# A change to a kernel

A Trainium2 kernel in raw Bass. Each change is traced through the code before it is run; then its result is given, and at the end why.

## The inputs

The reference program's inputs, by name, type and shape:

~~~text
x: float32 [2, 2048, 512]
cond_512: float32 [2, 256]
itok_BxS_0_999: int32 [2, 2048]
itok_BxS_0_4: int32 [2, 2048]
cond_64: float32 [2, 64]
fside_Bx32_0: float32 [2, 32]
mask_BxS_ik0: int32 [2, 2048]
L0_cond_weight: float32 [512, 512]
L0_cond_bias: float32 [512]
L0_cond_affine_w: float32 [512, 256]
L0_cond_affine_b: float32 [512]
L0_attn_alpha: float32 [1, 1, 512]
L0_attn_fc_w: float32 [512, 512]
L0_attn_fc_b: float32 [512]
L0_attn_fc_r_w: float32 [512, 512]
L0_attn_fc_r_b: float32 [512]
L0_attn_fc_i_w: float32 [512, 512]
L0_attn_fc_i_b: float32 [512]
L0_attn_fc_gate_w: float32 [512, 512]
L0_attn_fc_gate_b: float32 [512]
L0_attn_norm_w: float32 [512]
L0_attn_norm2_w: float32 [512]
L0_attn_mlp_gate_w: float32 [1536, 512]
L0_attn_mlp_gate_b: float32 [1536]
L0_attn_mlp_fc_w: float32 [1536, 512]
L0_attn_mlp_fc_b: float32 [1536]
L0_attn_out_w: float32 [512, 1536]
L0_attn_out_b: float32 [512]
L0_cond2_pw_g: float32 [500, 512]
L0_cond2_pw_b: float32 [500, 512]
L0_cond2_cp_g: float32 [5, 512]
L0_cond2_cp_b: float32 [5, 512]
L0_cond2_tm_g: float32 [5, 512]
L0_cond2_tm_b: float32 [5, 512]
L0_cond2_ms_g: float32 [3, 512]
L0_cond2_ms_b: float32 [3, 512]
L0_cond2_mem_W1: float32 [256, 512]
L0_cond2_mem_b1: float32 [512]
L0_cond2_mem_W2: float32 [512, 512]
L0_cond2_mem_b2: float32 [512]
L0_cond2_mem_g: float32 [512]
L0_cond2_mem_be: float32 [512]
L0_cond2_noi_W1: float32 [64, 512]
L0_cond2_noi_b1: float32 [512]
L0_cond2_noi_W2: float32 [512, 512]
L0_cond2_noi_b2: float32 [512]
L0_cond2_noi_g: float32 [512]
L0_cond2_noi_be: float32 [512]
L0_cond2_res_W1: float32 [32, 512]
L0_cond2_res_b1: float32 [512]
L0_cond2_res_W2: float32 [512, 512]
L0_cond2_res_b2: float32 [512]
L0_cond2_res_g: float32 [512]
L0_cond2_res_be: float32 [512]
L0_cond2_int_W1: float32 [3072, 512]
L0_cond2_int_b1: float32 [512]
L0_cond2_int_W2: float32 [512, 512]
L0_cond2_int_b2: float32 [512]
L0_cond2_int_g: float32 [512]
L0_cond2_int_be: float32 [512]
L0_cond2_aw: float32 [6]
L0_ffn_rhs: float32 [512, 512]
~~~

## The kernel

This version passes the check below. Parts that the changes do not touch are left out, as marked.

~~~python
import concourse.bass as bass
from concourse import mybir
from contextlib import ExitStack
F32 = mybir.dt.float32
F32R = mybir.dt.float32r
BF16 = mybir.dt.bfloat16
I32 = mybir.dt.int32
ALU = mybir.AluOpType
ACT = mybir.ActivationFunctionType
AX = mybir.AxisListType
RMAX = bass.bass_isa.ReduceOp.max
P = 128
D = 512
KT = D // P
BATCH, SEQ = 2, 2048
TOK = BATCH * SEQ
BT = 512
NB = TOK // BT
BPB = SEQ // BT
TT = BT // P
# ... lines 21 to 39 left out
KB = 1024
O2, Z0, G1, F1, O1, F2, G2, XT_AT, O0 = (KB * n for n in (120, 162, 32, 48, 64, 80, 96, 112, 16))
HR_AT, HF_AT, Z1, PR_AT, RSTD_AT, F0, G0, GG_AT, PF_AT, SMALL_AT = (KB * n for n in (0, 136, 144, 152, 160, 170, 186, 202, 204, 206))
HALF = 8 * KB
# ... lines 44 to 67 left out
LEAD = [None] + [FIRST[u] - 11 for u in (1, 2, 3)]
SQUARES_AT = [None, LEAD[1] + 1, LEAD[2], LEAD[3]]
TILES = ((0, 1), (0, 0), (1, 1), (1, 0))
# ... lines 71 to 77 stand in the diff
            "mix0": 30, "mix1": 31, "mix2": 32, "mix3": 33, "low0": 34, "low2": 35, "low3": 37, "wx0": 41, "wx2": 43,
            "hidden0": 42, "hidden1": 43, "hidden2": 44, "hidden3": 46}
def o_after(n):
    return OB * (n // FT) + (OB if n % FT == FT - 1 else n % FT + 1)
def adaln_attn_ffn_kernel(nc, ins, out):
# ... lines 83 to 87 left out
    x1T_d = nc.dram_tensor("x1T_d", (D, TOK), F32, kind="Internal").ap().rearrange("(k p) t -> p k t", p=P)
    stats_d = nc.dram_tensor("x1_stats_d", (NB, 2 * TT, P), F32, kind="Internal").ap()
    ctx = ExitStack()
    with ctx:
        ps = [ctx.enter_context(nc.psum_tensor(f"bank{i}", [P, 512], F32)) for i in range(8)]
        vec = ctx.enter_context(nc.sbuf_tensor("vec_sb", [P, NVEC], F32))
        ident = ctx.enter_context(nc.sbuf_tensor("ident_sb", [P, P], F32))
# ... lines 95 to 100 left out
        def at(name, shape, where, dt=F32):
            return nc.alloc_sbuf_tensor_at(name, shape, dt, offset=base + where)
        def following(sems, marks):
            return mlp_half(nc, at, sems, marks, ps, vec, v, ident, ones_r, eps6, ins, xT, hs2_d, x1_d, x1T_d, stats_d, p_d, out_v)
# ... lines 105 to 126 left out
def attention_half(nc, at, block, following, ps, vec, v, ident, ones_r, eps6, ins, xT, hs2_d):
    sems = []
    mem = ExitStack()
    with mem:
        def sb(name, shape, dt=F32):
            return mem.enter_context(nc.sbuf_tensor(name, shape, dt))
# ... lines 133 to 135 left out
        with nc.sbuf_tensor("attn_stage", [P, 5, 2, KT, D], F32) as stage:
# ... lines 137 to 196 left out
        C, HS, R, I = ps[0:2], ps[2:4], ps[4:6], ps[6:8]
# ... lines 198 to 205 left out
        def _(sp):
            def load(b):
                if not (isinstance(b, int) and b == 0):
                    sp.wait_ge(x_low, KT * b)
                sp.dma_start(xin[:], xT[:, :, bass.ts(b, BT)]).then_inc(x_loaded, 16)
# ... lines 211 to 220 left out
            def store_hs2(b):
                sp.wait_ge(hs2_done, KT * (b + 1))
                sp.dma_start(hs2_d[:, :, bass.ts(b, BT)], u[:]).then_inc(hs2_stored, 16)
            def load_weights(n):
                sp.dma_start(raw[:, n], ins[names[n]].rearrange("(k p) o -> p k o", p=P)).then_inc(w_loaded[n], 16)
            def prepare():
# ... lines 227 to 236 left out
                sp.dma_start(ident[:], ins["ident"]).then_inc(s_ident, 16)
# ... lines 238 to 554 left out
        def _(dve):
# ... lines 556 to 601 left out
            def tile(b, q, m):
# ... lines 603 to 608 left out
                dve.scalar_tensor_tensor(out=u[:, m, :], in0=HS[m % 2][:], scalar=v("fc_b", m),
                                         in1=ti[:, m % 2, :], op0=ALU.add, op1=ALU.mult).then_inc(u_done, 1)
                dve.wait_ge(a_exp, KT * b + m + 1)
                dve.tensor_scalar(a[:, m, :], a[:, m, :], 1.0, None, ALU.min).then_inc(a_min, 1)
            def body(b, q, nxt, nxt2):
# ... lines 614 to 653 left out
                for m in range(KT):
# ... lines 655 to 658 left out
                    dve.tensor_tensor_scan(so[:, m, :], a[:, m, :], u[:, m, :], carry[:, m, :],
                                           ALU.mult, ALU.add).then_inc(scanned, 1)
# ... lines 661 to 676 left out
            def prepare():
# ... lines 678 to 702 left out
                for b in range(BATCH):
                    dve.scalar_tensor_tensor(out=sty[:, :, b], in0=pv[:, :, b], scalar=float(WD) ** -0.5,
                                             in1=v("affine_b"), op0=ALU.mult, op1=ALU.add).then_inc(s_sty, 1)
# ... lines 706 to 715 left out
                dve.tensor_scalar(small[:, 20:28], I[1][:, 0:8], 1e-8, None, ALU.add).then_inc(s_dem_in, 1)
# ... lines 717 to 737 left out
def mlp_half(nc, at, sems, att, ps, vec, v, ident, ones_r, eps6, ins, xT, hs2_d, x1_d, x1T_d, stats_d, p_d, out_v):
# ... lines 739 to 762 left out
    X, Y, Z = (ps[0], ps[4]), (ps[1], ps[5]), (ps[2], ps[3])
# ... lines 764 to 786 left out
    xt = at("x_columns", [P, KT, BT], XT_AT)
# ... lines 788 to 792 left out
    t_ps, t_evac, t_stored = sem("x1_tok_ps"), sem("x1_tok_evac"), sem("x1_tok_stored")
    x_loaded, x_stored = sem("xt_loaded"), sem("x1_stored")
# ... lines 795 to 802 stand in the diff
    OUT_W = (NG - 7, NG - 5, NG - 3)
    def hook_bank(j):
        return (ps[2:4] if j < 8 else ps[6:8])[(j + 1) % 2]
    def hooks_at(b, j, table):
        return [n for n, s in table.items() if s == FT * (b - LAST_FIRST) + j]
# ... lines 808 to 814 left out
    ffn = conditioned_ffn(nc, at, cleared, ps, vec, v, ident, ones_r, ins, x1_d, x1T_d, stats_d, xt, out_v)
# ... lines 816 to 827 left out
    def sync_program(sp):
        last_small, last_w1, last_c_rows, last_w2, last_slots, last_late_slots, last_early, last_run = ffn["sync"](sp, last_of)
        def load_pair(u):
            for n in range(2):
                sp.dma_start(z[:, n], hs2_d[:, :, bass.ts(2 * u + n, BT)]).then_inc(z_loaded[n], 16)
# ... lines 833 to 882 left out
        def load_hs2(b):
            sp.dma_start(zt[b % 2][:], hs2_d[:, :, bass.ts(b, BT)]).then_inc(zt_loaded[b % 2], 16)
        def body(b):
# ... lines 886 to 898 left out
            if b:
                sp.wait_ge(r1, KT * b)
                sp.dma_start(x1T_d[:, :, bass.ts(b - 1, BT)], xt[:]).then_inc(x_stored, 16)
                sp.wait_ge(x_stored, 16 * b)
                sp.wait_ge(t_ps, TT * b)
            sp.dma_start(xt[:], xT[:, :, bass.ts(b, BT)]).then_inc(x_loaded, 16)
# ... lines 905 to 910 left out
            if b:
                sp.wait_ge(t_evac, TT * b)
                sp.dma_start(x1_d[:, bass.ds(TT * (b - 1), TT), :], rows_of[b - 1][:]).then_inc(t_stored, 16)
# ... lines 914 to 924 left out
    def tensor_program(pe):
# ... lines 926 to 1007 left out
        def to_tokens(b, t):
            pe.wait_ge(r1, KT * (b + 1))
            if t >= 2:
                pe.wait_ge(t_evac, TT * b + t - 1)
            for k in range(KT):
                i = pe.transpose(ACC[b % 2][t % 2][:, k * P:(k + 1) * P], xt[:, k, t * P:(t + 1) * P], ident[:])
            i.then_inc(t_ps, 1)
        def body(b):
            for j in range(FT):
                project_out(b, j)
# ... lines 1018 to 1024 stand in the diff
                    last_early(n)
        def early():
            mean_square(0, 0)
# ... lines 1028 to 1035 left out
    def scalar_program(act):
# ... lines 1037 to 1045 left out
        def sum_high(u, n):
            act.wait_ge(sq_add, 3 * (2 * u + n + 1))
            act.activation(su[u % 2][n][:, 0, :], sq[u % 2][n][:, 0, :], ACT.Copy).then_inc(su_hi, 1)
# ... lines 1049 to 1054 left out
        def operand_high(u, o):
# ... lines 1056 to 1072 left out
            act.activation(hop[p][o][:, 0], src, ACT.Copy).then_inc(hop_hi, 1)
        def weights_high(k, n):
# ... lines 1075 to 1079 left out
            act.activation(wb[k][:, 0, A11:S1], raw[k][:, A11:S1], ACT.Copy).then_inc(w_hi[k], 1)
        def weight_sums_high(k, n):
            act.wait_ge(w_sum[k], 4 * (n + 1))
            act.activation(wb[k][:, 0, S1:NM], ws[k][:], ACT.Copy).then_inc(w_hi[k], 1)
        def load_tile(n):
# ... lines 1085 to 1095 left out
            act.dma_start(pt[n % NPT][:], p_d[:, j, bass.ts(b, BT)]).then_inc(p_loaded[n % NPT], 16)
        def tile_high(n):
# ... lines 1098 to 1100 left out
            act.activation(pr[n % NPR][:, 0, :], pt[n % NPT][:], ACT.Copy).then_inc(p_high, 1)
            if n and n + NPT - 1 < NT:
                load_tile(n + NPT - 1)
        def out_weights_high(n):
            act.wait_ge(o_loaded[n], 16)
            act.activation(ow[n][:, 0], oraw[n][:], ACT.Copy).then_inc(o_hi, 1)
# ... lines 1107 to 1179 left out
        def evacuate_rows(b, t):
            act.wait_ge(t_ps, TT * b + t + 1)
            act.wait_ge(t_stored, 16 * b)
            if b == NB - 2:
                act.wait_ge(o_ps, o_after(FT * (NB - 1) + KT - 1))
            act.activation(rows_of[b][:, t, :], ACC[b % 2][t % 2][:], ACT.Copy).then_inc(t_evac, 1)
        def body(b):
            for j in range(FT):
                n = FT * b + j
# ... lines 1189 to 1195 stand in the diff
            if m == -1:
                squares(0, 0)
# ... lines 1198 to 1230 left out
    def gpsimd_program(pool):
        def weight_sums(k, n):
# ... lines 1233 to 1236 left out
            pool.tensor_tensor(s1, a21, a22, ALU.add).then_inc(w_sum[k], 1)
# ... lines 1238 to 1273 left out
    def vector_program(dve):
        last_early, front, last_run = ffn["vector"](dve, last_of, hook_bank)
        def add_squares(u, n):
# ... lines 1277 to 1279 left out
            dve.tensor_tensor(s[:, 0, :], s[:, 0, :], s[:, 1, :], ALU.add).then_inc(sq_add, 1)
            dve.wait_ge(sq_done, KT * (i + 1))
            dve.tensor_tensor(s[:, 2, :], s[:, 2, :], s[:, 3, :], ALU.add).then_inc(sq_add, 1)
            dve.wait_ge(sq_add, 3 * i + 2)
            dve.tensor_tensor(s[:, 0, :], s[:, 0, :], s[:, 2, :], ALU.add).then_inc(sq_add, 1)
# ... lines 1285 to 1297 left out
        def operand_sums(u, part):
# ... lines 1299 to 1305 left out
            else:
                dve.wait_ge(t_sum, 4 * u + 2)
                dve.tensor_tensor(t[T2][:], t[T3][:], half(0, 0), ALU.add).then_inc(t_sum, 1)
# ... lines 1309 to 1368 left out
        def product_21(i):
# ... lines 1370 to 1375 left out
            dve.scalar_tensor_tensor(out=po(i)[3][:], in0=X[1][:], scalar=v(names[1], 2 * VISITS[i][2] + 1), in1=gl[3][:],
                                     op0=ALU.add, op1=ALU.mult).then_inc(p_end, 1)
        def sum_out(g, t):
            k, i = g % 2, g // 2
            r, copied, bank, n, added = ((3, u2, Y, 2, c12), (2, v1, Z, 0, c11), (7, v5, X, 1, c22))[t]
# ... lines 1381 to 1388 left out
            dve.tensor_tensor((gl, po(i))[k][t][:], bank[k][:], cp[k][n][:], ALU.add).then_inc(added, 1)
# ... lines 1390 to 1405 left out
        def add_hs2(b, ks):
            dve.wait_ge(x_loaded, 16 * (b + 1))
            dve.wait_ge(zt_loaded[b % 2], 16 * (b // 2 + 1))
            for k in ks:
                dve.scalar_tensor_tensor(out=xt[:, k, :], in0=zt[b % 2][:, k, :], scalar=v("out_b", k), in1=xt[:, k, :],
                                         op0=ALU.add, op1=ALU.add).then_inc(r2, 1)
        def add_out(b):
            for c in range(KT):
                dve.wait_ge(o_ps, OB * b + FT + c)
                dve.wait_ge(r2, KT * b + c + 1)
                dve.tensor_tensor(xt[:, c, :], ACC[b % 2][c][:], xt[:, c, :], ALU.add).then_inc(r1, 1)
# ... lines 1417 to 1478 left out
def conditioned_ffn(nc, at, cleared, ps, vec, v, ident, ones_r, ins, x1_d, x1T_d, stats_d, xt, out_v):
    def sem(name):
        return nc.alloc_semaphore(name)
    used = [RSTD_AT]
# ... lines 1483 to 1493 left out
    xn = at("xhat_columns", [P, KT, BT], PR_AT)
    tn = at("time_columns", [P, 2, BT], HR_AT + 12 * KB)
    spread = at("x_scale_shift", [P, 2, BT], HR_AT)
# ... lines 1497 to 1500 left out
    stat_rows = at("stat_rows", [P, P], HR_AT + 6 * KB + 512)
# ... lines 1502 to 1520 left out
    xs = at("x1_columns", [P, 2, BT], O0 + 12 * KB)
# ... lines 1522 to 1529 left out
    fence = small("fence", [P, 4])
    id_ms = at("id_scale", [P, TOK // P], used[0], I32)
# ... lines 1532 to 1537 stand in the diff
    wm = small("mix", [P, 6])
    tmp = small("prep_small", [P, 24])
    hidin = small("cond_hidden_in", [P, 3, KT, BATCH])
    c_st = small("cond_stats", [P, 8])
    c_mv = small("cond_mean_var", [P, 4])
    rs = small("rstds_and_shifts", [P, 3, 2, TT])
# ... lines 1544 to 1559 left out
    wx = at("mixed_w1", [P, KT, D], G1 + HALF)
# ... lines 1561 to 1567 left out
    XS, HS, US = 0, 1, 2
# ... lines 1569 to 1575 left out
    S = {n: sem("f_" + n) for n in names}
    gathered = (sem("f_gathered0"), sem("f_gathered1"))
    cp_rows = sem("f_cp_rows")
    stat_ps, stat_rows_done = sem("f_stats_turned"), sem("f_stat_rows")
    stats_stored, stats_loaded, xn_mul, xn_add = (sem("f_stats_stored"), sem("f_stats_loaded"), sem("f_xhat_columns_scaled"),
# ... lines 1581 to 1592 left out
    b16_done, tb_ps, tab_done = sem("p_b16_scaled"), sem("p_bias_ps"), sem("p_table_done")
    wx_done = sem("p_wx_done")
    xs_loaded, first_loaded = (sem("f_x_loaded0"), sem("f_x_loaded1")), sem("f_first_x_loaded")
# ... lines 1596 to 1601 left out
    c_zero = sem("p_columns_zeroed")
    q_turned = [sem(f"p_q_turned{t}") for t in range(TT)]
    setup, SETUP = sem("p_setup"), {"states": 1, "half": 2, "sum": 3, "ident": 4, "tripled": 5, "row": 6}
# ... lines 1605 to 1613 left out
    FRONT = {"h": "th", "t": "tt", "s": "ts"}
# ... lines 1615 to 1619 left out
    QT_STEP = [9, 9, 10, 11]
    ABS_AT, W2_AT, PEAK_AT = 5, 8, QT_AT
    ITEMS_AT = {2: (4, 5), 4: (6, 7), 6: (8, 9, 10, 11), 10: (12, 13, 14, 15)}
# ... lines 1623 to 1629 stand in the diff
        items.append((FRONT[o], k, {"h": ("op_low", NS, s, 0), "t": ("t_prod", KT, k, 0), "s": ("s_prod", KT, k, 0)}[o]))
    order = []
    for s in range(NS):
        for later in ITEMS_AT.get(s, ()):
            add_items(later)
            order.append(("item", len(items) - 1))
        order.append(("main", s))
        for t in range(TT):
            if s == QT_STEP[t]:
                items.append(("qt", t, ("qt_evac", TT, t, -1)))
                order.append(("item", len(items) - 1))
        if FF_AT <= s < FF_AT + TT:
            items.append(("ff", s - FF_AT, ("ff_evac", TT, s - FF_AT, -1)))
# ... lines 1643 to 1657 left out
    def source(b, s):
# ... lines 1659 to 1661 left out
        return {"h": lambda: bank("th", k)[:], "t": lambda: tn[:, k % 2], "s": lambda: xn[:, k]}[o]()
    def item_no(kind, k):
        return next(n for n, it in enumerate(items) if it[0:2] == (kind, k))
    def bank(kind, k):
        return next(bank_of[n] for n, it in enumerate(items) if it[0] == kind and it[1] == k)
    def x_columns(b, k):
        return xs_first[:, k - 2] if isinstance(b, int) and b == 0 and k >= 2 else xs[:, k % 2]
    def sync_program(sp, mlp):
        def load(b):
            sp.dma_start(x1t[:], x1_d[:, bass.ds(TT * b, TT), :]).then_inc(S["x1_loaded"], 16)
        def load_ids(b):
            for m in range(KT):
                for name, at_row, n in (("id5", 0, 2 * NCP), ("id3", 2 * NCP, 2 * NMS), ("batch_id", NOH, 2 * BATCH)):
# ... lines 1675 to 1689 stand in the diff
                sp.dma_start(spread[:, c, :], stats_d[b:b + 1, c * TT:(c + 1) * TT].rearrange("n t p -> n (t p)").partition_broadcast(P))\
                  .then_inc(stats_loaded, 16)
# ... lines 1692 to 1756 left out
        def late_slots():
            sp.wait_ge(vec_ps, 1)
# ... lines 1759 to 1770 stand in the diff
            sp.wait_ge(tab_zero, 1)
            load_stats(0)
# ... lines 1773 to 1777 left out
        def prepare():
# ... lines 1779 to 1783 left out
            sp.dma_start(x1T_d[:, :, bass.ts(NB - 1, BT)], xt[:]).then_inc(mlp["stored"], 16)
            sp.wait_ge(S["op_low"], XF)
            sp.wait_ge(xn_mul, KT)
# ... lines 1787 to 1799 left out
    def tensor_program(pe, mlp, bank_at):
        def wait_bank(b, n, prev, nxt):
            m = n - len(ring)
            if m < 0:
                if not (isinstance(b, int) and b == 0):
                    pe.wait_ge(S["z_low"], KT * b)
                elif n in FREED:
                    pe.wait_ge(mlp["tok_evac"], LAST_ROWS + FREED[n])
# ... lines 1808 to 1819 stand in the diff
                    return
                m -= len(ring)
# ... lines 1822 to 1825 left out
            name, per, i, o = items[m][2]
            pe.wait_ge(S[name], per * (b + o) + i + 1)
        def last_tokens(ts):
            pe.wait_ge(mlp["x1"], KT * NB)
            for t in ts:
                for k in range(KT):
                    i = pe.transpose(ring[2 + t % 2][:, k * P:(k + 1) * P], xt[:, k, t * P:(t + 1) * P], ident[:])
                i.then_inc(mlp["tokens"], 1)
        def turn_stats(b, n, prev):
            wait_bank(b - 1, n, prev, True)
            pe.wait_ge(S["x_rs"], 2 * (b + 1))
            pe.transpose(bank_of[n][0:2 * TT, 0:P], rs[:, XS].rearrange("p c t -> p (c t)"), ident[:]).then_inc(stat_ps, 1)
# ... lines 1838 to 1925 left out
        def second(b, turns, ending=False):
# ... lines 1927 to 1943 left out
            if isinstance(b, int) and b == 0:
                pe.wait_ge(rhs_q, KT)
        def body(b, q, prev, nxt):
            for what, n in order if prev else first_order:
# ... lines 1948 to 1954 stand in the diff
                    continue
                elif prev or items[n][0] not in ("qt", "ff"):
                    item(b, q, n, prev, nxt)
                elif items[n][0:2] == ("qt", 0):
                    peak_item(n, am[:, 0], absmax, KT - 1)
                elif items[n][0:2] == ("qt", 2):
                    peak_item(n, am[:, 1], peak_wide, 1)
                elif items[n][0:2] == ("qt", 3):
# ... lines 1963 to 1994 left out
        def early(j):
            bank = bank_at(j)
# ... lines 1997 to 2005 left out
            elif j == 5:
                pe.wait_ge(hrow, 1)
                for k in range(KT):
                    x = pe.transpose(bank[:, k * P:k * P + 3 * GROUP], hid_rows[0:3 * GROUP, k * P:(k + 1) * P],
                                     ident[0:3 * GROUP, 0:3 * GROUP])
                x.then_inc(hrow_ps, 1)
            elif j == 6:
                pe.wait_ge(hid_done, 3)
                pe.wait_ge(ld["mw2"], 48)
                for i in range(3):
                    for k in range(KT):
                        x = pe.matmul(bank[GROUP * k:GROUP * (k + 1), :], hid[:, i, k, :], mw2[i][:, k, :],
                                      start=i == 0, stop=i == 2, tile_position=(0, GROUP * k))
                x.then_inc(vec_ps, 1)
            elif j == 7:
                pe.wait_ge(setup, SETUP["sum"])
                pe.wait_ge(vrow, 1)
# ... lines 2023 to 2028 stand in the diff
                x.then_inc(vec_tr, 1)
            elif j == 9:
                pe.wait_ge(vec_done, 6)
                for i in range(3):
                    pe.wait_ge(ld[f"slot{2 + i}"], 16)
                    for k in range(KT):
                        x = pe.matmul(bank[GROUP * k:GROUP * (k + 1), :], c_col[:, i, k, :], raw[2 + i][:, k, :], start=i == 0,
                                      stop=i == 2, tile_position=(0, GROUP * k))
# ... lines 2037 to 2042 stand in the diff
                        x = pe.matmul(bank[GROUP * k:GROUP * (k + 1), :], b_col[:, n, k, :], raw[slot][:, k, :], start=n == 0,
                                      stop=n == 2, tile_position=(0, GROUP * k))
                x.then_inc(tb_ps, 1)
            elif j == 11:
                pe.wait_ge(brow, 2)
                pe.matmul(bank[0:GROUP, :], sel[:], hid_rows[:], start=True, stop=False)
                pe.matmul(bank[0:GROUP, :], sel[:], part_rows[:], start=False, stop=True).then_inc(brow_ps, 1)
# ... lines 2050 to 2067 left out
    def scalar_program(act, mlp, bank_at):
        def load_x(b, k):
            if k < 2:
                act.wait_ge(S["op_low"], NS * (b - 1) + k + 3)
                act.wait_ge(xn_mul, KT * (b - 1) + k + 3)
            else:
                act.wait_ge(S["op_low"], NS * b + k - 1)
                act.wait_ge(xn_mul, KT * b + k - 1)
            act.dma_start(xs[:, k % 2], x1T_d[:, k, bass.ts(b, BT)]).then_inc(xs_loaded[k % 2], 16)
        def x_high(b, k):
            if not (isinstance(b, int) and b == 0):
                act.wait_ge(xs_loaded[k % 2], 16 * (2 * b + k // 2))
                act.wait_ge(S["z_tile"], KT * b)
            elif k < 2:
                act.wait_ge(xs_loaded[k], 16)
            else:
                act.wait_ge(first_loaded, 32)
            act.activation(op[:, k, 0, :], x_columns(b, k), ACT.Copy).then_inc(S["op_high"], 1)
        def front_high(b, s):
# ... lines 2087 to 2089 left out
            act.activation(op[:, s % 4, 0, :], source(b, s), ACT.Copy).then_inc(S["op_high"], 1)
        def last_rows_out(ts):
            for t in ts:
                act.wait_ge(mlp["tokens"], LAST_ROWS + t + 1)
                act.activation(last_rows[:, t, :], ring[2 + t % 2][:], ACT.Copy).then_inc(mlp["tok_evac"], 1)
        def centre(which, b, t, src, dst, pre, done):
            act.wait_ge(S[pre + "_rs"], 2 * (b + 1))
            act.activation(dst, src, ACT.Identity, scale=rs[:, which, 0, t:t + 1],
                           bias=rs[:, which, 1, t:t + 1]).then_inc(S[done], 1)
        def x_centre(b, ts=range(TT)):
            act.wait_ge(S["h_gain"], TT * b)
            for t in ts:
                centre(XS, b, t, x1t[:, t, :], xh[:, t, :], "x", "xh_done")
        def h_centre(b, ts=range(TT)):
            for t in ts:
                centre(HS, b, t, hn[:, t, :], hn[:, t, :], "h", "hn_done")
        def u_centre(b, ts=range(TT)):
# ... lines 2107 to 2116 stand in the diff
                           bias=MAGIC).then_inc(S["q_mul"], 1)
        def q_cast(b, t, ending=False):
            act.wait_ge(S["q_clip"], TT * b + t + 1)
# ... lines 2120 to 2123 left out
            act.activation(qb[:, t % 2, :], ut[:, t, :], ACT.Copy, bias=-MAGIC).then_inc(S["q_cast"], 1)
        def q_evac(t):
            act.wait_ge(S["qt_ps"], t + 1)
            act.activation(qT[t][:].rearrange("p k t -> p (k t)"), END_QT[t % 2][:].bitcast(BF16)[:, 0:BT],
                           ACT.Copy).then_inc(S["qt_evac"], 1)
# ... lines 2129 to 2133 left out
        def rhs_add_magic(ks):
            for k in ks:
                act.wait_ge(rhs_mul, k + 1)
                act.activation(rraw[:, k, :], rraw[:, k, :], ACT.Copy, bias=MAGIC).then_inc(rhs_add, 1)
        def rhs_round(ks):
            act.wait_ge(mlp["stored"], 16 * NB)
            for k in ks:
                act.wait_ge(rhs_clipped, k + 1)
                act.activation(rq[:, k, :], rraw[:, k, :], ACT.Copy, bias=-MAGIC).then_inc(rhs_q, 1)
        def hidden(b):
            if isinstance(b, int) and b == 0:
                act.wait_ge(tab_done, 1)
                act.wait_ge(mlp["tok_stored"], 16 * NB)
            for m in range(KT):
# ... lines 2148 to 2152 left out
                act.activation(zr[:, 0, m, :], tf[:, m % 2, :], ACT.Copy).then_inc(S["z_high"], 1)
        def body(b, q, prev, nxt):
            for s in range(NS):
                if not prev and s in (2, 6):
# ... lines 2157 to 2165 stand in the diff
                if not prev and s == XC_AT:
                    x_centre(1)
# ... lines 2168 to 2175 left out
                if not prev and s == 3:
                    act.wait_ge(gain_loaded, 16)
                    act.activation(gain_hi[:], gain_raw[:], ACT.Copy).then_inc(gain_high, 1)
                if not prev and s == ABS_AT:
                    rhs_magnitude()
                if not prev and s == W2_AT:
                    act.wait_ge(ld["w2"], 16)
                    act.activation(w2[:, 0], w2raw[:], ACT.Copy).then_inc(w2_hi, 1)
                if not prev and s == PEAK_AT + 1:
                    act.wait_ge(peak_ps, 1)
                    for n in range(2):
                        act.wait_ge(rhs_scale, n + 1)
                        act.activation(am[:, 1 - n, :].rearrange("p (c j) -> p c j", c=KT),
                                       peak[:, n + 1].unsqueeze(2).broadcast_to([P, KT, P]), ACT.Copy).then_inc(peak_wide, 1)
                if not prev and s == PEAK_AT + 3:
                    act.wait_ge(peak_ps, 2)
                    act.activation(rsc[:], bank("qt", 2)[:], ACT.Copy).then_inc(peak_read, 1)
                if not prev and s == PEAK_AT + 4:
                    act.wait_ge(peak_ps, 3)
                    act.activation(am[:, 1, :], bank("qt", 3)[:], ACT.Copy).then_inc(peak_read, 1)
# ... lines 2196 to 2217 left out
        def last(b):
            c = b - 1
            def centre_of(t):
# ... lines 2221 to 2223 left out
                act.activation(ut[:, t, :], A[t][:], ACT.Identity, scale=rs[:, US, 0, t:t + 1],
                               bias=rs[:, US, 1, t:t + 1]).then_inc(S["u_norm"], 1)
# ... lines 2226 to 2234 left out
        def split_high(i):
            slot, n = SLOT[i]
            act.wait_ge(ld[f"slot{slot}"], 16)
            act.activation(w1[n][:, 0], raw[slot][:], ACT.Copy, scale=wm[:, slot:slot + 1]).then_inc(w_hi, 1)
        def early(j):
            bank = bank_at(j) if j in PE_HOOK else None
# ... lines 2241 to 2244 left out
            elif j == 4:
                act.wait_ge(hid_ps, 1)
                act.activation(hid_rows[0:3 * GROUP, :], bank[0:3 * GROUP, :], ACT.Copy).then_inc(hrow, 1)
# ... lines 2248 to 2252 left out
            elif j == 6:
                act.wait_ge(vec_ps, 1)
                act.activation(part_rows[:], bank[:], ACT.Copy).then_inc(vrow, 1)
            elif j == 8:
                act.wait_ge(soft, 5)
                split_high(0)
            elif j == 9:
                act.wait_ge(cst_ps, 1)
                act.activation(hid_rows[:], bank[:], ACT.Copy).then_inc(brow, 1)
            elif j == 10:
                split_high(1)
                act.wait_ge(tb_ps, 1)
                act.activation(part_rows[:], bank[:], ACT.Copy).then_inc(brow, 1)
            elif j == 11:
                act.wait_ge(brow_ps, 1)
                act.activation(hid_rows[0:GROUP], bank[0:GROUP, :], ACT.Copy).then_inc(brow, 1)
            elif j == "wx":
                for k in range(KT):
                    act.wait_ge(wx_done, 2 + k + 1)
                    act.activation(w1[0][:, 0, k], wx[:, k], ACT.Copy).then_inc(wx_hi, 1)
            elif j in ("centre0", "centre2"):
# ... lines 2274 to 2280 left out
        def prepare():
            act.wait_ge(brow, 3)
            act.activation(t_hi[0:NR], hid_rows[0:NR, :], ACT.Copy).then_inc(brow, 1)
# ... lines 2284 to 2290 left out
    def gpsimd_program(pool, mlp):
        FENCES = TT + 2
        def gather(b, t):
# ... lines 2294 to 2299 left out
            pool.indirect_dma_start(gb[:, t % 2, :], None, ins["pw_gb"][:],
                                    bass.IndirectOffsetOnAxis(ap=idx[:, t:t + 1], axis=0))\
                .then_inc(gathered[t % 2], 16)
        def gather_cp(b, t, rows_read=TT):
# ... lines 2304 to 2307 left out
                pool.tensor_tensor(fence[:, 3:4], mh4[:, 0:1], mh4[:, 0:1], ALU.mult).then_inc(S["g_fence"], 1)
            pool.indirect_dma_start(gc[:, t, :], None, ins["cp_rows"][:],
# ... lines 2310 to 2318 stand in the diff
            if not first:
                pool.wait_ge(xs_loaded[k % 2], 16 * (2 * b + k // 2))
                pool.wait_ge(S["op_low"], NS * (b - 1) + XF + KT + 2 * k + 2)
            elif k < 2:
                pool.wait_ge(xs_loaded[k], 16)
# ... lines 2324 to 2332 stand in the diff
            pool.wait_ge(S[done], 2 * b + 1)
            pool.tensor_tensor(rs[:, which, 1, :], rs[:, which, 1, :], rs[:, which, 0, :], ALU.mult).then_inc(S[done], 1)
        def h_rows(b):
            for t in range(TT):
# ... lines 2337 to 2341 left out
                pool.tensor_tensor(hn[:, t, :], hn[:, t, :], gb[:, t % 2, D:2 * D], ALU.add).then_inc(S["h_bias"], 1)
                if t + 2 < TT:
                    gather(b, t + 2)
                if isinstance(b, int) and b == 0 and t == 2:
# ... lines 2346 to 2356 left out
        def tail_gain(b):
            for t in range(TT):
# ... lines 2359 to 2361 left out
                pool.tensor_tensor(ut[:, t, :], ut[:, t, :], rows[:, 2, :], ALU.add).then_inc(S["u_bias"], 1)
        def tail_add(b, ts):
            for t in ts:
                pool.wait_ge(S["ff_evac"], TT * b + t + 1)
                pool.wait_ge(res_loaded[t % 2], 16 * (2 * b + t // 2 + 1))
                pool.tensor_tensor(ut[:, t, :], ut[:, t, :], xres[:, t % 2, :], ALU.add).then_inc(S["added"], 1)
# ... lines 2368 to 2403 left out
        def last(b):
            c = b - 1
            def scale_of(t):
                pool.wait_ge(S["u_ve"], 2 * c + 2 * (t + 1))
                pool.tensor_tensor(rs[:, US, 0, t:t + 1], rs[:, US, 0, t:t + 1], mh4[:, 0:1], ALU.pow).then_inc(S["u_rs"], 1)
# ... lines 2409 to 2411 left out
            def bias_of(t):
                pool.wait_ge(S["u_gain"], TT * c + t + 1)
                pool.tensor_tensor(ut[:, t, :], ut[:, t, :], rows[:, 2, :], ALU.add).then_inc(S["u_bias"], 1)
# ... lines 2415 to 2420 left out
    def vector_program(dve, mlp, bank_at):
# ... lines 2422 to 2433 left out
        def moments(which, b, src, ready, pre, free, tiles=range(TT)):
# ... lines 2435 to 2443 left out
            for t in range(TT):
                dve.bn_aggr(mv[:, which, t, :], st[:, which, t, :]).then_inc(S[pre + "_ag"], 1)
# ... lines 2446 to 2455 stand in the diff
            moments(XS, b, lambda t: x1t[:, t, :], ("x1_loaded", lambda t: 16 * (b + 1)), "x", ("xh_done", TT * b), tiles)
        def h_moments(b, tiles=range(TT)):
# ... lines 2458 to 2463 left out
        def gain_product(b, s):
            o, k = steps[s]
            dve.wait_ge(S[FRONT[o] + "_ps"], KT * b + k + 1)
            dve.wait_ge(xn_add, KT * b + k + 1)
            dve.tensor_tensor(source(b, s), xn[:, k], bank(FRONT[o], k)[:], ALU.mult).then_inc(S[o + "_prod"], 1)
        def gain_table():
            dve.wait_ge(gain_high, 1)
            dve.scalar_tensor_tensor(out=gains[:], in0=gain_hi[:].bitcast(F32), scalar=rowid[:, 2:3], in1=gain_raw[:],
                                     op0=ALU.mult, op1=ALU.add).then_inc(gain_done, 1)
        def front_low(b, s):
            dve.wait_ge(S["op_high"], NS * b + s + 1)
            dve.tensor_tensor(op[:, s % 4, 1, :], source(b, s), op[:, s % 4, 0, :].bitcast(F32), ALU.subtract).then_inc(S["op_low"], 1)
# ... lines 2476 to 2486 left out
        def take_u(b):
# ... lines 2488 to 2490 left out
            for t in range(TT):
# ... lines 2492 to 2494 left out
                dve.tensor_tensor(ut[:, t, :], A[t][:], rows[:, 0, :], ALU.add).then_inc(S["u_evac"], 1)
# ... lines 2496 to 2538 left out
        def first_steps():
# ... lines 2540 to 2546 left out
            front_low(0, 6)
            front_low(0, 7)
# ... lines 2549 to 2552 left out
            gain_product(0, 9)
            front_low(0, 8)
            front_low(0, 9)
# ... lines 2556 to 2568 stand in the diff
            h_moments(1, [1])
            split_second(0)
            gain_product(0, 12)
            gain_product(0, 13)
            front_low(0, 12)
            front_low(0, 13)
# ... lines 2575 to 2577 left out
            front_low(0, 14)
            h_moments(1, [3])
            front_low(0, 15)
# ... lines 2581 to 2601 left out
        def early(j):
            r6 = slice(0, 3 * BATCH)
            c_b2, c_g, c_be = (r[r6] for r in c_rows)
            if j == 0:
# ... lines 2606 to 2610 left out
                dve.tensor_copy(identb[:], ident[:]).then_inc(setup, 1)
            elif j == 1:
# ... lines 2613 to 2616 left out
                dve.tensor_tensor(id_row[:], id_row[:], id_ms[:], ALU.add).then_inc(setup, 1)
# ... lines 2618 to 2629 left out
            elif j == 5:
# ... lines 2631 to 2642 left out
                for b in range(BATCH):
                    dve.tensor_tensor(hidin[:, :, :, b], hid_p[:, :, :, b], b1, ALU.add).then_inc(hid_in, 1)
            elif j == 7:
                dve.wait_ge(vrow_ps, 1)
                dve.tensor_tensor(cv[r6], bank_at(j)[r6, :], c_b2, ALU.add).then_inc(c_chain, 1)
# ... lines 2648 to 2652 left out
                dve.tensor_scalar(c_mv[r6, 2:3], c_mv[r6, 1:2], 1e-5, None, ALU.add).then_inc(var_in, 1)
            elif j == "scaled":
                dve.wait_ge(var_rs, 1)
                dve.tensor_scalar(cv[r6], cv[r6], c_mv[r6, 0:1], c_mv[r6, 2:3], ALU.subtract, ALU.mult).then_inc(c_chain, 1)
                dve.wait_ge(c_chain, 4)
                dve.tensor_tensor(cv[r6], cv[r6], c_g, ALU.mult).then_inc(c_chain, 1)
# ... lines 2659 to 2665 stand in the diff
                    for part in range(2):
                        to = NOH + BATCH * part
                        dve.tensor_scalar(c_col[:, i, :, to:to + BATCH], vT[:, :, BATCH * i:BATCH * (i + 1)],
                                          wm[:, 2 + i:3 + i], None, ALU.mult).then_inc(vec_done, 1)
            elif j == "mix0":
                dve.wait_ge(cst_ps, 1)
                dve.tensor_scalar(wx[:], raw[2][:], wm[:, 2:3], None, ALU.mult).then_inc(wx_done, 1)
            elif j == "mix1":
                dve.wait_ge(wx_done, 1)
                dve.scalar_tensor_tensor(out=wx[:], in0=raw[3][:], scalar=wm[:, 3:4], in1=wx[:], op0=ALU.mult,
                                         op1=ALU.add).then_inc(wx_done, 1)
            elif j in ("mix2", "mix3"):
                dve.wait_ge(wx_done, 2)
                for k in ((0, 1) if j == "mix2" else (2, 3)):
                    dve.scalar_tensor_tensor(out=wx[:, k], in0=raw[4][:, k], scalar=wm[:, 4:5], in1=wx[:, k],
                                             op0=ALU.mult, op1=ALU.add).then_inc(wx_done, 1)
# ... lines 2682 to 2690 left out
        def mixed_low(k):
            dve.wait_ge(wx_hi, k + 1)
            dve.tensor_tensor(w1[0][:, 1, k], wx[:, k], w1[0][:, 0, k].bitcast(F32), ALU.subtract).then_inc(wx_lo, 1)
# ... lines 2694 to 2711 left out
        def split_low(slot, n, ks):
            dve.wait_ge(w_hi, n)
            dve.wait_ge(tb_ps, 1)
# ... lines 2715 to 2728 left out
        def rhs_peak():
            dve.wait_ge(peak_ps, 1)
            dve.tensor_reduce(peak[:, 0], bank("qt", 0)[:].rearrange("p (c j) -> p c j", c=KT), op=ALU.max,
                              axis=AX.X).then_inc(peak_read, 1)
            dve.wait_ge(peak_read, 1)
            dve.tensor_scalar(peak[:, 1], peak[:, 0], 1e-12, 1.0 / 127, ALU.max, ALU.mult).then_inc(rhs_scale, 1)
            dve.wait_ge(rhs_scale, 1)
            dve.reciprocal(peak[:, 2], peak[:, 1]).then_inc(rhs_scale, 1)
# ... lines 2737 to 2745 left out
        def last(b):
            c = b - 1
            def moments_of(t):
# ... lines 2749 to 2755 left out
                dve.tensor_scalar(rs[:, US, 0, t:t + 1], mv[:, US, t, 1:2], 1e-5, None, ALU.add).then_inc(S["u_ve"], 1)
                dve.tensor_scalar(rs[:, US, 1, t:t + 1], mv[:, US, t, 0:1], -1.0, None, ALU.mult).then_inc(S["u_ve"], 1)
# ... lines 2758 to 2760 left out
            def residual_of(t):
                dve.wait_ge(S["ff_evac"], TT * c + t + 1)
                dve.wait_ge(S["x1_loaded"], 16 * b)
                dve.tensor_tensor(ut[:, t, :], ut[:, t, :], x1t[:, t, :], ALU.add).then_inc(S["end_made"], 1)
# ... lines 2765 to 2861 left out
~~~

## The check

Each version is built for the chip and then run in the instruction-level simulator with its race detector on. The run must end, and the outputs must be finite and agree with the reference within bounds. A version can fail by a data race, a semaphore race, a deadlock, NaN or inf, wrong values, a read of memory that it has not written, or a refusal by the build. The simulator fills memory that was never written with NaN and refuses most reads of bytes that still belong to an earlier tile.

## Change 1, to the kernel above

~~~diff
--- before.py
+++ after.py
@@ -71,7 +71,7 @@
 OB = FT + KT - 1
 NT = NB * FT
 LAST_FIRST = NB - 4
-PE_HOOK = {4: 13, 5: 16, 6: 19, 7: 22, 8: 25, 9: 28, 10: 31, 11: 33}
+PE_HOOK = {4: 13, 5: 16, 6: 19, 7: 22, 8: 25, 9: 28, 10: 28, 11: 33}
 ACT_HOOK = {2: 9, 4: 15, 5: 18, 6: 21, 8: 27, 9: 30, 10: 33, 11: 35, "centre0": 36, "centre2": 37, "wx": 38,
             "high": 47}
 DVE_HOOK = {0: 3, 1: 6, "moments0": 7, "moments1": 8, "moments2": 11, "moments3": 12, 3: 13, 5: 18, 7: 24, "scaled": 25, 8: 27,
@@ -795,8 +795,8 @@
     zt_loaded = (sem("hs2_again0"), sem("hs2_again1"))
     r1, r2 = sem("mlp_added"), sem("hs2_added")
     ACC = [ps[0:4], ps[4:8]]
-    TOK_PE = {2: 0, 3: 1, 4: 2, 5: 3}
-    TOK_ACT = {5: 0, 6: 1, 7: 2, 8: 3}
+    TOK_PE = {2: (0, 1), 5: (2, 3)}
+    TOK_ACT = {5: (0, 1), 8: (2, 3)}
     R2_AT = {9: (0, 1), 10: (2, 3)}
     ADD_AT = 2
     HEAD = 3
@@ -1018,7 +1018,8 @@
                 if b == 0 and j == 0:
                     last_product(NG - 1)
                 if b and j in TOK_PE:
-                    to_tokens(b - 1, TOK_PE[j])
+                    for t in TOK_PE[j]:
+                        to_tokens(b - 1, t)
                 for n in hooks_at(b, j, PE_HOOK):
                     ready(n - 1)
                     pe.wait_ge(r1, KT * b)
@@ -1189,7 +1190,8 @@
                 if n >= HEAD:
                     tile_high(n)
                 if b and j in TOK_ACT:
-                    evacuate_rows(b - 1, TOK_ACT[j])
+                    for t in TOK_ACT[j]:
+                        evacuate_rows(b - 1, t)
                 for h in hooks_at(b, j, ACT_HOOK):
                     last_early(h)
         def early(m):
@@ -1532,6 +1534,7 @@
     st = small("stats", [P, 3, TT, 6])
     mv = small("mean_var", [P, 3, TT, 2])
     sT = small("states_sb", [P, KT, GROUP])
+    first_rows = at("first_stat_rows", [P, P], used[0] - 512)
     sel = small("group_sum", [P, GROUP])
     peak = small("rhs_peak", [P, 3, KT])
     aw = small("aw_sb", [P, 6])
@@ -1623,7 +1626,8 @@
     GAINS_AT = {6: (8, 9), 7: (10, 11), 10: (12, 13), 11: (14, 15)}
     BIAS_AT = 10
     PEAK = {0: 1, 2: 2, 3: 3}
-    STAT_QT, STAT_AT = 1, 11
+    FIRST_STAT_QT, FIRST_STAT_AT = 1, 10
+    STAT_QT, STAT_AT = 2, 11
     items = []
     def add_items(s):
         o, k = steps[s]
@@ -1675,15 +1679,13 @@
                     sp.dma_start(ids[GROUP * m + at_row:GROUP * m + at_row + n, :],
                                  ins[name][:, bass.ts(b, BT)].partition_broadcast(n)).then_inc(S["ids_loaded"], 16)
         def store_first_stats():
-            sp.wait_ge(S["x_rs"], 2)
-            for c in range(2):
-                sp.dma_start(stats_d[0, c * TT:(c + 1) * TT].rearrange("t p -> (t p)").rearrange("(p t) -> p t", t=TT), rs[:, XS, c, :])\
-                  .then_inc(stats_stored, 16)
+            sp.wait_ge(stat_rows_done, 1)
+            sp.dma_start(stats_d[0], first_rows[0:2 * TT, :]).then_inc(stats_stored, 16)
         def store_stats(b):
-            sp.wait_ge(stat_rows_done, b)
+            sp.wait_ge(stat_rows_done, b + 1)
             sp.dma_start(stats_d[b], stat_rows[0:2 * TT, :]).then_inc(stats_stored, 16)
         def load_stats(b):
-            sp.wait_ge(stats_stored, 32 + 16 * b)
+            sp.wait_ge(stats_stored, 16 * (b + 1))
             if b:
                 sp.wait_ge(xn_add, KT * b)
             for c in range(2):
@@ -1759,12 +1761,12 @@
             load_slot(0)
             load_slot(1)
         def early():
+            sp.wait_ge(tb_ps, 1)
+            for k in range(2):
+                sp.dma_start(xs[:, k], x1T_d[:, k, bass.ts(0, BT)]).then_inc(xs_loaded[k], 16)
             sp.wait_ge(mlp["hs2"], KT * NB)
             for k in range(2, KT):
                 sp.dma_start(xs_first[:, k - 2], x1T_d[:, k, bass.ts(0, BT)]).then_inc(first_loaded, 16)
-            sp.wait_ge(tb_ps, 1)
-            for k in range(2):
-                sp.dma_start(xs[:, k], x1T_d[:, k, bass.ts(0, BT)]).then_inc(xs_loaded[k], 16)
             store_first_stats()
             sp.wait_ge(S["xh_done"], TT)
             load(1)
@@ -1808,12 +1810,12 @@
                 return
             while m >= 0 and items[m][0] == "qt" and prev:
                 if nxt and items[m][1] == STAT_QT:
-                    pe.wait_ge(stat_rows_done, b + 1)
+                    pe.wait_ge(stat_rows_done, b + 2)
                     return
                 m -= len(ring)
             while m >= 0 and items[m][0] in ("qt", "ff") and not prev:
-                if items[m][0:2] == ("qt", STAT_QT):
-                    pe.wait_ge(stat_rows_done, 1)
+                if items[m][0:2] == ("qt", FIRST_STAT_QT):
+                    pe.wait_ge(stat_rows_done, 2)
                     return
                 if items[m][0] == "qt" and items[m][1] in PEAK:
                     pe.wait_ge(peak_read, PEAK[items[m][1]])
@@ -1948,7 +1950,7 @@
                 if what == "main":
                     if n < NS - LG:
                         main(b, n)
-                elif items[n][0:2] == ("qt", STAT_QT):
+                elif items[n][0:2] == ("qt", STAT_QT if prev else FIRST_STAT_QT):
                     if nxt:
                         turn_stats(b + 1, n, prev)
                 elif prev and items[n][0] == "qt":
@@ -2023,6 +2025,8 @@
                 pe.matmul(bank[0:GROUP, :], sel[:], part_rows[:], start=True, stop=True).then_inc(vrow_ps, 1)
             elif j == 8:
                 pe.wait_ge(c_chain, 6)
+                pe.wait_ge(S["x_rs"], 2)
+                pe.transpose(bank[0:2 * TT, P:2 * P], rs[:, XS].rearrange("p c t -> p (c t)"), ident[:]).then_inc(stat_ps, 1)
                 for k in range(KT):
                     x = pe.transpose(bank[:, 6 * k:6 * k + 6], cv[0:3 * BATCH, k * P:(k + 1) * P],
                                      ident[0:3 * BATCH, 0:3 * BATCH])
@@ -2037,6 +2041,7 @@
                 x.then_inc(cst_ps, 1)
             elif j == 10:
                 pe.wait_ge(b16_done, 4)
+                pe.wait_ge(stat_rows_done, 1)
                 for n, slot in enumerate((0, 1, 5)):
                     pe.wait_ge(ld[f"slot{slot}"], 16)
                     for k in range(KT):
@@ -2107,10 +2112,10 @@
             for t in ts:
                 centre(US, b, t, ut[:, t, :], ut[:, t, :], "u", "u_norm")
         def stats_out(b):
-            act.wait_ge(stat_ps, b)
+            act.wait_ge(stat_ps, b + 1)
             if not (isinstance(b, int) and b == 1):
-                act.wait_ge(stats_stored, 16 + 16 * b)
-            act.activation(stat_rows[0:2 * TT, :], bank("qt", STAT_QT)[0:2 * TT, 0:P], ACT.Copy).then_inc(stat_rows_done, 1)
+                act.wait_ge(stats_stored, 16 * b)
+            act.activation(stat_rows[0:2 * TT, :], bank("qt", FIRST_STAT_QT if isinstance(b, int) and b == 1 else STAT_QT)[0:2 * TT, 0:P], ACT.Copy).then_inc(stat_rows_done, 1)
         def q_mul(b, t):
             act.wait_ge(S["inv_done"], TT * b + t + 1)
             act.activation(ut[:, t, :], ut[:, t, :], ACT.Copy, scale=sc[:, 2, t:t + 1],
@@ -2157,9 +2162,11 @@
                     last_rows_out([0, 1] if s == 2 else [2, 3])
                 if prev and MUL_AT <= s < MUL_AT + TT:
                     q_mul(b - 1, s - MUL_AT)
+                if not prev and s == FIRST_STAT_AT:
+                    stats_out(1)
                 if XF <= s + AHEAD < NS:
                     front_high(b, s + AHEAD)
-                if nxt and s == STAT_AT:
+                if prev and nxt and s == STAT_AT:
                     stats_out(b + 1)
                 if prev and nxt and XC_AT <= s < XC_AT + 2:
                     x_centre(b + 1, [2 * (s - XC_AT), 2 * (s - XC_AT) + 1])
@@ -2310,9 +2317,7 @@
                                     bass.IndirectOffsetOnAxis(ap=row_now[:, t:t + 1], axis=0)).then_inc(cp_rows, 16)
         def by_tile(columns):
             return columns.rearrange("p (t q) -> p t q", t=TT)
-        def spread_of(b, c):
-            if isinstance(b, int) and b == 0:
-                return spread[:, c, :].rearrange("p (q t) -> p t q", t=TT)
+        def spread_of(c):
             return by_tile(spread[:, c, :])
         def xhat_columns(b, k):
             first = isinstance(b, int) and b == 0
@@ -2324,9 +2329,9 @@
             else:
                 pool.wait_ge(first_loaded, 32)
             pool.wait_ge(stats_loaded, 32 * (b + 1))
-            pool.tensor_tensor(by_tile(xn[:, k]), by_tile(x_columns(b, k)), spread_of(b, 0), ALU.mult).then_inc(xn_mul, 1)
+            pool.tensor_tensor(by_tile(xn[:, k]), by_tile(x_columns(b, k)), spread_of(0), ALU.mult).then_inc(xn_mul, 1)
             pool.wait_ge(xn_mul, KT * b + k + 1)
-            pool.tensor_tensor(by_tile(xn[:, k]), by_tile(xn[:, k]), spread_of(b, 1), ALU.add).then_inc(xn_add, 1)
+            pool.tensor_tensor(by_tile(xn[:, k]), by_tile(xn[:, k]), spread_of(1), ALU.add).then_inc(xn_add, 1)
         def rsqrt(which, ready, done, b):
             pool.wait_ge(S[ready], 2 * (b + 1))
             pool.tensor_tensor(rs[:, which, 0, :], rs[:, which, 0, :], mh4[:, 0:TT], ALU.pow).then_inc(S[done], 1)
@@ -2446,10 +2451,7 @@
             dve.wait_ge(S[pre + "_fence"], b + 1)
             dve.wait_ge(S[pre + "_ag"], TT * (b + 1))
             if which == XS and not (isinstance(b, int) and b == 0):
-                if isinstance(b, int) and b == 1:
-                    dve.wait_ge(stats_stored, 32)
-                else:
-                    dve.wait_ge(stat_ps, b - 1)
+                dve.wait_ge(stat_ps, b)
             dve.tensor_scalar(rs[:, which, 0, :], mv[:, which, :, 1], 1e-5, None, ALU.add).then_inc(S[pre + "_ve"], 1)
             dve.tensor_scalar(rs[:, which, 1, :], mv[:, which, :, 0], -1.0, None, ALU.mult).then_inc(S[pre + "_ve"], 1)
         def x_moments(b, tiles=range(TT)):
@@ -2556,13 +2558,13 @@
             gain_product(0, 10)
             gain_product(0, 11)
             rhs_maximum()
+            front_low(0, 10)
             split_low(*SLOT[2], [1])
+            front_low(0, 11)
+            rhs_peak()
             split_low(*SLOT[1], [2])
             table_rows_now(1)
-            front_low(0, 10)
-            front_low(0, 11)
             split_low(*SLOT[2], [2])
-            rhs_peak()
             h_moments(1, [0])
             split_low(*SLOT[1], [3])
             split_low(*SLOT[2], [3])
@@ -2659,7 +2661,9 @@
                 dve.wait_ge(c_chain, 5)
                 dve.tensor_tensor(cv[r6], cv[r6], c_be, ALU.add).then_inc(c_chain, 1)
             elif j == 8:
+                dve.wait_ge(stat_ps, 1)
                 dve.wait_ge(vec_tr, 1)
+                dve.tensor_copy(first_rows[0:2 * TT, :], bank_at(8)[0:2 * TT, P:2 * P]).then_inc(stat_rows_done, 1)
                 dve.wait_ge(c_zero, 2)
                 vT = bank_at(j)[:, 0:6 * KT].rearrange("p (k c) -> p k c", k=KT)
                 for i in range(3):
~~~

### Trace

1. Hunks in order.
- `PE_HOOK[10]` goes 31 to 28, sharing a step with hook 9.
- `TOK_PE`/`TOK_ACT` become pairs, with loops in PE and ACT `body` (`t_ps`, `t_evac`, ACC banks).
- New `first_rows`, 512 bytes per partition at `used[0] - 512`, just after `sT`.
- `FIRST_STAT_QT, FIRST_STAT_AT = 1, 10`; `STAT_QT` becomes 2.
- Sync: block 0 stats leave as `first_rows[0:8]`; `stats_stored` counts 16 per block; `stat_rows_done` shifts by one; `xs` loads precede the `hs2` wait.
- PE: `wait_bank`, `body`, a stats transpose in hook 8, a wait in hook 10.
- ACT: `stats_out` counts, bank and position. Pool: `spread_of` loses its block-0 layout.
- DVE: wait before `rs` is rewritten, order in `first_steps`, copy in hook 8.

2. Token pairs. PE at j=2 transposes t=0,1 into `ACC[..][0]` and `[1]`; at j=5, t=2 waits `t_evac >= TT*b+1` and t=3 waits `TT*b+2`. ACT evacuates 0,1 at its j=5. Could PE at j=5 and ACT at j=5 hold each other? ACT needs `t_ps` of t=0,1, issued by PE at j=2, so it moves, then PE moves. ACT's j=8 needs PE's j=5. The old table had PE at j=4 waiting on ACT at j=5, which was tighter. Reads and writes of one bank alternate through `t_ps` and `t_evac`. For `b == NB - 2` ACT waits for tile index KT-1 = 3 of block 7, which PE projects before j=5. The sync wait `t_ps >= TT*b` and the wait `t_evac >= TT*b` still name totals of four per block.

3. Two hooks at step 28. `hook_bank(8)` and `hook_bank(10)` are `ps[7]`; `hook_bank(9)` and `hook_bank(11)` are `ps[6]`. Can hook 10 overwrite what DVE still reads from hook 8? Hook 9 waits `vec_done >= 6`, covering all six column products; hook 10 adds `stat_rows_done >= 1`, covering the `first_rows` copy. ACT reads `ps[6]` at its step 30 while PE writes `ps[7]`: different banks. Hook 11 writes `ps[6]` after `brow >= 2`, and ACT's hook 9 copy is the first of those increments.

4. Can hook 10 hang at 28? DVE hook 8 is at 27 and hook 9 already depended on it at 28. Slots 0 and 1 are loaded behind `vec_ps`, from PE hook 6. The producer of `b16_done` and the body of `ready` are left out; neither is guessed. No printed line makes either wait for PE work after step 28.

5. Hook 8's new transpose. Input `rs[:, XS]` is 128 by 8, output `[0:8, P:2P]` of `ps[7]`, fp32, with `ident` square: the same form as `turn_stats`. The vector transposes write columns 0 to 23. These are disjoint columns in one bank, written by one engine in order, and nothing accumulates, so cleared `has_written` bits do not matter, as the Trainium skill says for packed transposes ("PSUM — Partial Sum Buffer"). DVE waits `stat_ps >= 1` and `vec_tr >= 1` before reading, so PE has finished with the bank; the next PE write there is hook 10. `x_rs >= 2` comes from Pool; the early Pool calls are left out, and the DVE moments stand at 7 to 12, well before 25.

6. `first_rows` over `sT`. `sT` has KT * GROUP * 4 bytes; GROUP is 32 from `tile_position=(0, GROUP * k)`, so 512 bytes, exactly the alias. Are `sT`'s readers done? It holds the condition states; the hidden product must precede `hid_ps`, then `hid_done`, `vec_ps`, `c_chain` and `vec_tr`, and DVE waits `vec_tr`. Matmuls complete in order, so an `sT` read in an earlier PE hook is over. Its exact readers are left out. Writer before reader is clear: `tensor_copy` fills rows 0:8, sync waits `stat_rows_done >= 1`.

7. Layout. The row index of the transpose is c*TT+t, the column is p. `stats_d[0]` has shape (8, 128). `load_stats` flattens rows c*TT to (c+1)*TT as "t p", and `by_tile` reads "(t q)". The old block-0 permutation is dropped on both sides, so the order matches.

8. Counts. `stat_ps`: hook 8 gives 1, `turn_stats(b)` gives b+1. `stats_out(1)` waits 2; `stats_out(b)` waits b+1. Moments of b rewrite `rs` after `stat_ps >= b`, the transpose of b-1. `stat_rows_done`: DVE gives 1, `stats_out(b)` gives b+1; `store_stats(b)` waits b+1; body b's bank waits use b+2, in body 0 that is 2. `stats_stored`: load b waits 16(b+1); `stats_out(2)` waits 32, blocks 0 and 1 stored. All agree. Two engines raise `stat_rows_done`: could ACT's increment meet the waits for 1? `stats_out(1)` follows `stat_ps >= 2`, from a PE instruction behind hook 10's wait for 1, so DVE's increment is always first.

9. Banks of the stats. Body 0 turns at item ("qt",1), step 9, because ("qt",2) is a peak item there; ACT reads `FIRST_STAT_QT` for b==1. Later bodies turn at ("qt",2), step 10, read at s=11. `wait_bank` skips unused qt items and stops at the right one in each branch.

10. ACT now runs `stats_out(1)` at s=10 before `front_high(b, 10 + AHEAD)`. It waits for PE's step 9 item, which needs `x_rs >= 4`. Could DVE's `x_moments(1)` lie behind the held `front_high`? Its line is not printed. PE already stopped at that item before the change, so it must precede `gain_product(0, 12)`, whose items come at step 10; the printed span from products 10 and 11 to 12 holds no such call. No cycle follows. `rhs_peak` after `front_low(0, 11)` needs `peak_ps >= 1` from the qt 0 item, behind `rhs_maximum`; moving it forward releases ACT's `rhs_scale` wait and PE's `peak_read` wait sooner.

11. The `xs` loads now wait only `tb_ps`. `xs` sits at `O0 + 12 * KB`, perhaps over a raw slot. DVE "low0" to "low3" at 34 to 37, and ACT `split_high(1)` at 33, may still read slots after `tb_ps` at 28. Did the `hs2` wait order them? Sync's `early` must stand after body 7's x load, since `r2 >= KT*NB` needs it and sync issues it. That load is behind `sp.wait_ge(r1, KT * b)` with b=7, so `add_out(6)` has completed. With hooks up to 47 over four blocks FT looks like 12, putting `ADD_AT` of block 7 at step 38, past low3. The last tile of block 6, at step 35, needs ACT's `tile_high(83)`, past hook 10. Those reads are thus ordered. Any other occupant used between 38 and 45 is left out.

12. Weighing. No count, bank or layout disagrees. The riskiest access is the early `xs` DMA, closed by sync's in-order `r1 >= KT*7`; next is `first_rows` over `sT`, closed by `vec_tr`. The remaining doubt is hidden occupants of those bytes and the unseen `b16_done`. The forecast is a pass, with a data race as the likeliest alternative.

Verdict before the run: it passes the check (chance of passing: 75 in 100).

### Result

The version passed the check. It also gave the right result on a Trainium2 chip.

## Why change 1 passed

A near version failed with a data race:

~~~text
PsumBankConflict: PSUM bank conflict (core 0): DVE READ(bank7) and the earlier PE WRITE(bank7) both use PSUM bank 7, partitions 0-31, and nothing orders them: the earlier instruction is PE instruction #5003 and engine DVE is only synchronized with PE instructions through #5002.
Prior Instruction I-6545 :  PE Matmult wait:S[f_x_rs]>=2 out=[dt.float32@bank7_set+128:[[512, 8], [1, 128]]] in=[dt.float32@ident_sb_set:[[128, 128], [1, 128]], dt.float32@rstds_and_shifts_193_set:[[24, 128], [1, 8]]] start_tensor_calc=True stop_tensor_calc=True is_transpose=True tile_size=(128, 32) tile_position=(0, 0)  update:S[f_stats_turned]++1
[cut]
~~~

From that version to this one:

~~~diff
--- before.py
+++ after.py
@@ -73,5 +73,5 @@
 LAST_FIRST = NB - 4
 PE_HOOK = {4: 13, 5: 16, 6: 19, 7: 22, 8: 25, 9: 28, 10: 28, 11: 33}
-ACT_HOOK = {2: 9, 4: 15, 5: 18, 6: 21, 8: 27, "stat": 27, 9: 30, 10: 33, 11: 35, "centre0": 36, "centre2": 37, "wx": 38,
+ACT_HOOK = {2: 9, 4: 15, 5: 18, 6: 21, 8: 27, 9: 30, 10: 33, 11: 35, "centre0": 36, "centre2": 37, "wx": 38,
             "high": 47}
 DVE_HOOK = {0: 3, 1: 6, "moments0": 7, "moments1": 8, "moments2": 11, "moments3": 12, 3: 13, 5: 18, 7: 24, "scaled": 25, 8: 27,
@@ -2026,10 +2026,10 @@
             elif j == 8:
                 pe.wait_ge(c_chain, 6)
+                pe.wait_ge(S["x_rs"], 2)
+                pe.transpose(bank[0:2 * TT, P:2 * P], rs[:, XS].rearrange("p c t -> p (c t)"), ident[:]).then_inc(stat_ps, 1)
                 for k in range(KT):
                     x = pe.transpose(bank[:, 6 * k:6 * k + 6], cv[0:3 * BATCH, k * P:(k + 1) * P],
                                      ident[0:3 * BATCH, 0:3 * BATCH])
                 x.then_inc(vec_tr, 1)
-                pe.wait_ge(S["x_rs"], 2)
-                pe.transpose(bank[0:2 * TT, P:2 * P], rs[:, XS].rearrange("p c t -> p (c t)"), ident[:]).then_inc(stat_ps, 1)
             elif j == 9:
                 pe.wait_ge(vec_done, 6)
@@ -2264,7 +2264,4 @@
                 act.wait_ge(soft, 5)
                 split_high(0)
-            elif j == "stat":
-                act.wait_ge(stat_ps, 1)
-                act.activation(first_rows[0:2 * TT, :], bank_at(8)[0:2 * TT, P:2 * P], ACT.Copy).then_inc(stat_rows_done, 1)
             elif j == 9:
                 act.wait_ge(cst_ps, 1)
@@ -2665,5 +2662,7 @@
                 dve.tensor_tensor(cv[r6], cv[r6], c_be, ALU.add).then_inc(c_chain, 1)
             elif j == 8:
+                dve.wait_ge(stat_ps, 1)
                 dve.wait_ge(vec_tr, 1)
+                dve.tensor_copy(first_rows[0:2 * TT, :], bank_at(8)[0:2 * TT, P:2 * P]).then_inc(stat_rows_done, 1)
                 dve.wait_ge(c_zero, 2)
                 vT = bank_at(j)[:, 0:6 * KT].rearrange("p (k c) -> p k c", k=KT)
~~~

The easiest place to break was hook 8. PE now writes `bank[0:2 * TT, P:2 * P]` in bank 7, the bank that also receives the small vector transposes DVE reads as `vT`. DVE must not touch the bank until both kinds of write are over.

Two things hold this. PE issues the stats transpose before the loop that ends in `x.then_inc(vec_tr, 1)`, and DVE waits `stat_ps` for 1 and `vec_tr` for 1 before any read. Before PE reuses the bank in hook 10, it has waited for `vec_done` 6 (hook 9) and `stat_rows_done` 1.

The near version issued the stats transpose after the `vec_tr` increment, and DVE waited for `vec_tr` only. The message fits: PE #5003, with `wait:S[f_x_rs]>=2` and output at `bank7_set+128`, conflicts with a DVE read, and DVE is synchronized only through #5002. The DVE instruction is not named; it is likely a product that reads `vT`. Disjoint columns did not help. The PSUM page gives the rule: accesses by two engines must be kept apart by bank and quadrant, not by address.

The near version also had ACT copy the rows out of bank 7 with no printed order against DVE's reads. That pair is not reported. Moving the copy to DVE removes it.

The trace in hindsight. The outcome rests mainly on step 5, which names both DVE waits for bank 7, and on step 3, which covers the reuse by hook 10. Step 12 ranked the `xs` loads and `first_rows` as riskier than bank 7, while the near run broke at bank 7; the trace had still closed that place.

Steps 4, 6, 10 and 11 rested partly on left-out lines: the producer of `b16_done`, the readers of `sT`, the place of `x_moments(1)`, and other occupants of the `xs` bytes. The simulator run settles that none of these gives a deadlock or a reported race in this build. The chip gave the right result as well. The doubt about `x_rs` in step 5 closes the same way.

To carry over. When a PE write is added to a PSUM bank that another engine already reads, check that the reader's waits cover the last PE write into that bank and quadrant, even if the columns differ, and that the bank's next writer waits for every reader.
